# A change to a kernel

A Trainium2 kernel in raw Bass for eight cores. Each change is traced through the code before it is run; then its result is given, and at the end why.

## The inputs

From the reference program:

~~~python
kernel_name = 'mk_prb_d1_jaxref_1024_7d342d'
def setup_inputs(seed: int = 0):
    np.random.seed(seed)
    _w = jnp.asarray
    def _L0_attn_setup():
        import jax, jax.numpy as jnp
        import numpy as np
        _PAIRS = [(0, 1), (0, 2), (0, 3), (1, 2), (1, 3), (2, 3)]
        _J6 = jnp.array([[0, 0, 0, 0, 0, 1], [0, 0, 0, 0, -1, 0], [0, 0, 0, 1, 0, 0], [0, 0, 1, 0, 0, 0], [0, -1, 0, 0, 0, 0], [1, 0, 0, 0, 0, 0]], dtype=jnp.float32)
        _SCALE = 6.0 ** (-0.5)
        def exterior(p1, p2):
            parts = [p1[..., i] * p2[..., j] - p1[..., j] * p2[..., i] for i, j in _PAIRS]
            L = jnp.stack(parts, axis=-1)
            n = jnp.maximum(jnp.linalg.norm(L, axis=-1, keepdims=True), 1e-12)
            return L / n
        key = jax.random.key(seed)
        ks = jax.random.split(key, 9)
        B, T, D, H = (2, 2048, 1024, 16)
        s = D ** (-0.5)
        return {'x': jax.random.normal(ks[0], (B, T, D), dtype=jnp.float32), 'W1_q': jax.random.normal(ks[1], (4 * H, D), dtype=jnp.float32) * s, 'W2_q': jax.random.normal(ks[2], (4 * H, D), dtype=jnp.float32) * s, 'W1_k': jax.random.normal(ks[3], (4 * H, D), dtype=jnp.float32) * s, 'W2_k': jax.random.normal(ks[4], (4 * H, D), dtype=jnp.float32) * s, 'W_v': jax.random.normal(ks[5], (D, D), dtype=jnp.float32) * s, 'b_v': jnp.zeros((D,), dtype=jnp.float32), 'W_out': jax.random.normal(ks[6], (D, D), dtype=jnp.float32) * s, 'b_out': jnp.zeros((D,), dtype=jnp.float32)}
    _L0_attn_in = _L0_attn_setup()
    def _L0_ffn_setup():
        import jax, jax.numpy as jnp
        import numpy as np
        OUT_FEATURES = 512
        IN_FEATURES = 512
        def _unfold_tt(G1, G2):
            W = jnp.einsum('abcd,cefg->abefdg', G1, G2)
            return W.reshape(OUT_FEATURES, IN_FEATURES)
        key = jax.random.key(seed)
        ks = jax.random.split(key, 5)
        std = np.sqrt(2.0 / IN_FEATURES).astype(np.float32)
        x = jax.random.normal(ks[0], (8, 4096, 2 * IN_FEATURES), dtype=jnp.float32)
        G1_R = jax.random.uniform(ks[1], (1, 32, 4, 32), jnp.float32, -std, std)
        G2_R = jax.random.uniform(ks[2], (4, 16, 1, 16), jnp.float32, -std, std)
        G1_I = jax.random.uniform(ks[3], (1, 32, 4, 32), jnp.float32, -std, std)
        G2_I = jax.random.uniform(ks[4], (4, 16, 1, 16), jnp.float32, -std, std)
        bias_real = jnp.zeros((OUT_FEATURES,), jnp.float32)
        bias_imag = jnp.zeros((OUT_FEATURES,), jnp.float32)
        return {'x': x, 'G1_R': G1_R, 'G2_R': G2_R, 'G1_I': G1_I, 'G2_I': G2_I, 'bias_real': bias_real, 'bias_imag': bias_imag}
    _L0_ffn_in = _L0_ffn_setup()
    _d = {
        "L0_attn_x": _L0_attn_in["x"],
        "L0_attn_W1_q": _L0_attn_in["W1_q"],
        "L0_attn_W2_q": _L0_attn_in["W2_q"],
        "L0_attn_W1_k": _L0_attn_in["W1_k"],
        "L0_attn_W2_k": _L0_attn_in["W2_k"],
        "L0_attn_W_v": _L0_attn_in["W_v"],
        "L0_attn_b_v": _L0_attn_in["b_v"],
        "L0_attn_W_out": _L0_attn_in["W_out"],
        "L0_attn_b_out": _L0_attn_in["b_out"],
        "L0_ffn_G1_R": _L0_ffn_in["G1_R"],
        "L0_ffn_G2_R": _L0_ffn_in["G2_R"],
        "L0_ffn_G1_I": _L0_ffn_in["G1_I"],
        "L0_ffn_G2_I": _L0_ffn_in["G2_I"],
        "L0_ffn_bias_real": _L0_ffn_in["bias_real"],
        "L0_ffn_bias_imag": _L0_ffn_in["bias_imag"],
    }
    _x0 = _d["L0_attn_x"]
    _d["L0_attn_x"] = jax.random.normal(jax.random.fold_in(jax.random.key(seed), 1), (32, 2048, 1024), dtype=_x0.dtype)
    del _x0
    return _d
~~~

## The kernel

This version passes the check below.

~~~python
import numpy as np
from collections import deque
from contextlib import ExitStack
import concourse.bass as bass
import concourse.mybir as mybir
from concourse.bass import AP
from concourse.bass_utils import run_bass_kernel_spmd
F32 = mybir.dt.float32
BF16 = mybir.dt.bfloat16
AF = mybir.ActivationFunctionType
OP = mybir.AluOpType
AX = mybir.AxisListType
NB = 4
T = 2048
D = 1024
H = 16
CH = 4
NCH = 4
RING = 20
SCALE = 6.0 ** (-0.5)
LN2 = 0.6931471805599453
COMP = [3, 2, 0, 1]
class Sem:
    def __init__(self, stack, nc, name):
        self.h = stack.enter_context(nc.semaphore(name))
        self.n = 0
        self.had = {}
    def inc(self, instr, k=1):
        instr.then_inc(self.h, k)
        self.n += k
        return self.n
    def wait(self, eng, n):
        if n > self.had.get(id(eng), 0):
            eng.wait_ge(self.h, n)
            self.had[id(eng)] = n
def view(t, off, dims, p0=0, np_=128):
    a = t[:]
    row = a.ap[0][0]
    return AP(a.tensor, a.offset + p0 * row + off, [[row, np_]] + [list(d) for d in dims])
def dview(a, off, dims):
    return AP(a.tensor, a.offset + off, [list(d) for d in dims])
def build(nb=NB):
    nc = bass.Bass("TRN2", target_bir_lowering=False, dynamic_dma_scratch_size=4096)
    def din(name, shape):
        return nc.dram_tensor(name, list(shape), F32, kind="ExternalInput").ap()
    x_d = din("x", [nb * T, D])
    wqk_d = din("wqkT", [D, 256])
    wv_d = din("wvT", [D, D])
    wo_d = din("woP", [D, D])
    bv_d = din("bvP", [128, 8])
    bout_d = din("bout", [D])
    bri_d = din("bri", [D])
    g1_d = din("g1x", [2, 32, 128])
    g2_d = din("g2x", [2, 16, 64])
    tri_d = din("c_tri", [128, 256])
    y_d = nc.dram_tensor("y", [nb * T, D], F32, kind="ExternalOutput").ap()
    st = ExitStack()
    def sb(name, cols, dtype):
        return st.enter_context(nc.sbuf_tensor(name, [128, cols], dtype))
    with st:
        wqk = sb("wqk", 8 * 256, BF16)
        wv = sb("wv", 8 * 1024, BF16)
        wo = sb("wo", 8 * 1024, BF16)
        wr = sb("wr", 4 * 512, BF16)
        wi = sb("wi", 4 * 512, BF16)
        wn = sb("wn", 4 * 512, BF16)
        xnT = [sb(f"xnT{i}", CH * 1024, BF16) for i in range(4)]
        vt = sb("vt", RING * 1024, BF16)
        fk = sb("fk", RING * 512, BF16)
        fq = [sb(f"fq{i}", 4 * 512, BF16) for i in range(2)]
        oT = [sb(f"oT{i}", 8 * 512, BF16) for i in range(2)]
        ex = [sb(f"ex{i}", 4 * 512, BF16) for i in range(3)]
        xst = [sb(f"xst{i}", D, F32) for i in range(3)]
        xb = [sb(f"xb{i}", D, F32) for i in range(2)]
        xnb = [sb(f"xnb{i}", D, BF16) for i in range(2)]
        fpad = sb("fpad", 2 * 1024, BF16)
        qks = sb("qks", 8 * 96, F32)
        ua = sb("ua", 4 * 96, F32)
        ub = sb("ub", 4 * 96, F32)
        n2 = sb("n2", 64, F32)
        rn = sb("rn", 64, F32)
        stat = [sb(f"stat{i}", 16, F32) for i in range(2)]
        rden = sb("rden", 512, F32)
        outb = sb("outb", D, F32)
        tri = sb("tri", 256, BF16)
        ones = sb("ones", 32, BF16)
        cvec = sb("cvec", 2, F32)
        bvs = sb("bvs", 8, F32)
        bvh = sb("bvh", 16, BF16)
        def ps(name, cols):
            return st.enter_context(nc.psum_tensor(name, [128, cols], F32))
        S = ps("S", 2048)
        OA = ps("OA", 512)
        OB = ps("OB", 512)
        DN = ps("DN", 512)
        F = ps("F", 512)
        def sem(name):
            return Sem(st, nc, "sem_" + name)
        tS, vS, sS, gS = sem("t"), sem("v"), sem("s"), sem("g")
        d_wqk, d_wo, d_c = sem("wqk"), sem("wo"), sem("c")
        d_wv = [sem(f"wv{i}") for i in range(2)]
        d_tri, d_g2, d_b = sem("tri"), sem("g2"), sem("b")
        d_x = [sem(f"x{i}") for i in range(3)]
        d_xt = [sem(f"xt{i}") for i in range(2)]
        d_f = sem("f")
        d_xb = [sem(f"xb{i}") for i in range(2)]
        d_y = [sem(f"y{i}") for i in range(2)]
        TE, VE, SE, GE, SY = nc.tensor, nc.vector, nc.scalar, nc.gpsimd, nc.sync
        NT = nb * T // 128
        NC = NT // CH
        f_free = [0]
        x_used = [0, 0, 0]
        xt_in = {}
        xnb_free = [None, None]
        xt_used = {}
        f_in = {}
        fpad_free = [None]
        v_in = {}
        o_in = {}
        o_used = {}
        q_used = [0, 0]
        kv_used = {}
        s_free = [0, 0]
        ex_free = [0, 0, 0]
        acc_free = [0, 0]
        xb_in = [0, 0]
        outb_in = [0]
        ffn_in = [0]
        def wait_for(eng, token):
            if token is not None:
                token[0].wait(eng, token[1])
        ident = tri[:, 128:256]
        d_tri.inc(GE.dma_start(tri[:], tri_d), 16)
        d_wqk.inc(GE.dma_start(view(wqk, 0, [[256, 8], [1, 256]]),
                               dview(wqk_d, 0, [[256, 128], [128 * 256, 8], [1, 256]])), 16)
        for half in range(2):
            for q in range(2):
                d_wv[half].inc(GE.dma_start(view(wv, q * 4096 + half * 512, [[1024, 4], [1, 512]]),
                                            dview(wv_d, q * 512 * 1024 + half * 512,
                                                  [[1024, 128], [128 * 1024, 4], [1, 512]])), 16)
        for q in range(4):
            d_wo.inc(GE.dma_start(view(wo, q * 2048, [[1024, 2], [1, 1024]]),
                                  dview(wo_d, q * 256 * 1024, [[1024, 128], [128 * 1024, 2], [1, 1024]])), 16)
        for i in range(3):
            d_x[i].inc(SY.dma_start(xst[i][:], x_d[i * 128:(i + 1) * 128, :]), 16)
        vS.inc(VE.memset(cvec[:, 0:1], 1e-5))
        vS.inc(VE.memset(cvec[:, 1:2], 20 * LN2))
        vS.inc(VE.memset(ones[:], 1.0))
        vS.inc(VE.memset(fpad[:], 0.0))
        consts = vS.n
        def load_x(t):
            s = t % 3
            if t >= 3:
                vS.wait(SY, x_used[s])
                d_x[s].inc(SY.dma_start(xst[s][:], x_d[t * 128:(t + 1) * 128, :]), 16)
        def ln_stats(t):
            s, q = t % 3, stat[t % 2]
            d_x[s].wait(VE, 16 * (t // 3 + 1))
            vS.inc(VE.bn_stats(q[:, 0:6], xst[s][:, 0:512]))
            vS.inc(VE.bn_stats(q[:, 6:12], xst[s][:, 512:1024]))
            vS.wait(VE, vS.n)
            return vS.inc(VE.bn_aggr(q[:, 12:14], q[:, 0:12]))
        def ln_rstd(t, stats):
            q = stat[t % 2]
            vS.wait(SE, max(stats, consts))
            sS.inc(SE.activation(q[:, 14:15], q[:, 13:14], AF.Ln, bias=cvec[:, 0:1]))
            sS.wait(SE, sS.n)
            return sS.inc(SE.activation(q[:, 15:16], q[:, 14:15], AF.Exp, scale=-0.5))
        def ln_apply(t, rstd, on_pe=False):
            s, q, u = t % 3, stat[t % 2], t % 2
            c = t // CH
            sS.wait(VE, rstd)
            wait_for(VE, xnb_free[u])
            x_used[s] = vS.inc(VE.tensor_scalar(xnb[u][:], xst[s][:], q[:, 12:13], q[:, 15:16],
                                                OP.subtract, OP.mult))
            if on_pe:
                transpose_x(t)
                return
            vS.wait(SY, x_used[s])
            if c >= 4:
                tS.wait(SY, xt_used[c - 4])
            dst = view(xnT[c % 4], (t % CH) * 1024, [[128, 8], [1, 128]])
            xt_in[t] = xnb_free[u] = (d_xt[u], d_xt[u].inc(SY.dma_start_transpose(dst, xnb[u][:]), 16))
        def ln_pieces(t, then):
            got = []
            def apply():
                ln_apply(t, got[1])
                then()
            return [("v", lambda: got.append(ln_stats(t))),
                    ("s", lambda: got.append(ln_rstd(t, got[0]))),
                    ("v", apply)]
        def transpose_pe(p, blocks):
            sS.wait(TE, s_free[p])
            d_tri.wait(TE, 16)
            for k, blk in enumerate(blocks):
                ins = TE.matmul(S[:, p * 1024 + k * 128:p * 1024 + (k + 1) * 128], blk, ident,
                                start=True, stop=True)
            return tS.inc(ins)
        def transpose_x(t):
            p, u = t % 2, t % 2
            vS.wait(TE, x_used[t % 3])
            mm = transpose_pe(p, [xnb[u][:, k * 128:(k + 1) * 128] for k in range(8)])
            xnb_free[u] = (tS, mm)
            tS.wait(SE, mm)
            o = (t % CH) * 1024
            s_free[p] = sS.inc(SE.activation(xnT[t // CH][:, o:o + 1024], S[:, p * 1024:(p + 1) * 1024],
                                             AF.Copy))
            xt_in[t] = (sS, sS.n)
        def transpose_features(t0):
            for j in range(2):
                t, p = t0 + j, j
                mm = transpose_pe(p, [fpad[:, j * 1024 + k * 128:j * 1024 + (k + 1) * 128] for k in range(8)])
                tS.wait(SE, mm)
                sS.inc(SE.activation(view(fq[0], t * 128, [[512, 4], [1, 128]]),
                                     view(S, p * 1024, [[128, 4], [1, 128]]), AF.Copy))
                s_free[p] = sS.inc(SE.activation(fk[:, t * 512:t * 512 + 512],
                                                 S[:, p * 1024 + 512:(p + 1) * 1024], AF.Copy))
            fpad_free[0] = (tS, mm)
            f_in[t0 // 2] = (sS, sS.n)
        def xnT_of(t, kc):
            o = (t % CH) * 1024 + kc * 128
            return xnT[(t // CH) % 4][:, o:o + 128]
        def evicted(n):
            f_free[0] = n
            background()
        def qk_unit(c, p, on_pe=False):
            t0 = c * CH + 2 * p
            d_wqk.wait(TE, 16)
            vS.wait(TE, f_free[0])
            for j in range(2):
                wait_for(TE, xt_in[t0 + j])
                for kc in range(8):
                    ins = TE.matmul(F[:, j * 256:(j + 1) * 256], xnT_of(t0 + j, kc),
                                    wqk[:, kc * 256:(kc + 1) * 256], start=(kc == 0), stop=(kc == 7))
                    if (j, kc) == (1, 7):
                        tS.inc(ins)
                    yield 0.5
            while ext:
                ext.popleft()[1]()
            tS.wait(VE, tS.n)
            vS.inc(VE.tensor_copy(view(qks, 0, [[96, 8], [1, 64]]), view(F, 0, [[64, 8], [1, 64]])))
            n = vS.inc(VE.tensor_copy(view(qks, 64, [[96, 8], [1, 32]]), view(F, 16, [[64, 8], [1, 32]])))
            ext.extend(exterior_pieces(t0, on_pe))
            evicted(n)
        def exterior_pieces(t0, on_pe=False):
            def plane(v, slot, n):
                return view(qks, v * 96 + slot * 16, [[192, 4], [1, n * 16]])
            def plane3(v, slot):
                return view(qks, v * 96 + slot * 16, [[192, 4], [16, 3], [1, 16]])
            def one3(v):
                return view(qks, v * 96, [[192, 4], [0, 3], [1, 16]])
            def first(t, half):
                return view(t, half * 48, [[96, 4], [1, 48]])
            def first3(t, half):
                return view(t, half * 48, [[96, 4], [16, 3], [1, 16]])
            def products():
                vS.wait(VE, f_tok)
                vS.inc(VE.tensor_tensor(first(ua, 0), plane(0, 2, 3), plane(1, 3, 3), OP.mult))
                vS.inc(VE.tensor_tensor(first(ub, 0), plane(0, 3, 3), plane(1, 2, 3), OP.mult))
                vS.inc(VE.tensor_tensor(first3(ua, 1), plane3(0, 1), one3(1), OP.mult))
                vS.inc(VE.tensor_tensor(first3(ub, 1), one3(0), plane3(1, 1), OP.mult))
            def squares():
                vS.wait(VE, vS.n)
                vS.inc(VE.tensor_tensor(ua[:], ua[:], ub[:], OP.subtract))
                vS.wait(VE, vS.n)
                vS.inc(VE.tensor_tensor(ub[:], ua[:], ua[:], OP.mult))
            got = []
            def norms():
                vS.wait(VE, vS.n)
                vS.inc(VE.tensor_reduce(view(n2, 0, [[16, 4], [1, 16]]),
                                        view(ub, 0, [[96, 4], [1, 16], [16, 6]]), AX.X, OP.add))
                vS.wait(VE, vS.n)
                vS.inc(VE.tensor_scalar(n2[:], n2[:], 1e-24, None, OP.max))
                got.append(vS.n)
            def rsqrt():
                vS.wait(SE, max(got[0], consts))
                sS.inc(SE.activation(rn[:], n2[:], AF.Ln, scale=2.0 ** 40))
                sS.wait(SE, sS.n)
                got.append(sS.inc(SE.activation(rn[:], rn[:], AF.Exp, scale=-0.5, bias=cvec[:, 1:2])))
            def scale():
                sS.wait(VE, got[1])
                wait_for(VE, fpad_free[0])
                def heads(off, n):
                    return (view(fpad, off, [[1024, 2], [32, 16], [1, n]]))
                def comps(off, n):
                    return view(ua, off, [[192, 2], [1, 16], [16, n]])
                def rnb(side, n):
                    return view(rn, side * 16, [[32, 2], [1, 16], [0, n]])
                vS.inc(VE.tensor_tensor(heads(0, 6), comps(0, 6), rnb(0, 6), OP.mult))
                vS.inc(VE.tensor_tensor(heads(512, 3), comps(96 + 48, 3), rnb(1, 3), OP.mult))
                vS.inc(VE.tensor_tensor(heads(515, 3), comps(96, 3), rnb(1, 3), OP.mult))
                c = t0 // CH
                if on_pe:
                    vS.wait(TE, vS.n)
                    transpose_features(t0)
                    return
                vS.wait(SY, vS.n)
                tS.wait(SY, q_used[c % 2])
                b = t0 // 16
                if b >= 1:
                    tS.wait(SY, kv_used[b - 1] if t0 % 16 >= CH else kv_used.get(b - 2, 0))
                for j in range(2):
                    t = t0 + j
                    d_f.inc(SY.dma_start_transpose(
                        view(fq[c % 2], (t % CH) * 128, [[512, 4], [1, 128]]),
                        fpad[:, j * 1024:j * 1024 + 512]), 16)
                    d_f.inc(SY.dma_start_transpose(
                        view(fk, (t % RING) * 512, [[128, 4], [1, 128]]),
                        fpad[:, j * 1024 + 512:j * 1024 + 1024]), 16)
                f_in[t0 // 2] = fpad_free[0] = (d_f, d_f.n)
            f_tok = vS.n
            return [("v", products), ("v", squares), ("v", norms), ("s", rsqrt), ("v", scale)]
        def v_unit(t, half):
            wait_for(TE, xt_in[t])
            d_wv[half].wait(TE, 32)
            vS.wait(TE, f_free[0])
            for kc in range(8):
                ins = TE.matmul(F[:], xnT_of(t, kc),
                                wv[:, kc * 1024 + half * 512:kc * 1024 + half * 512 + 512],
                                start=(kc == 0), stop=(kc == 7))
                if kc == 7:
                    tS.inc(ins)
                yield 1.0
            tS.wait(VE, tS.n)
            b = t // 16
            if b >= 1:
                tS.wait(VE, kv_used[b - 1] if t % 16 >= CH else kv_used.get(b - 2, 0))
            if t == 2 * CH:
                gS.wait(VE, ffn_in[0])
            o = (t % RING) * 1024 + half * 512
            v_in[t, half] = vS.inc(VE.tensor_copy(vt[:, o:o + 512], F[:]))
            evicted(v_in[t, half])
        def load_xb(t):
            s = t % 2
            d_y[s].wait(SY, 16 * (t // 2))
            if t < 2:
                vS.wait(SY, outb_in[0])
            d_xb[s].inc(SY.dma_start(xb[s][:], x_d[t * 128:(t + 1) * 128, :]), 16)
            d_xb[s].wait(GE, d_xb[s].n)
            vS.wait(GE, outb_in[0])
            for h in range(2):
                gS.inc(GE.tensor_tensor(xb[s][:, h * 512:(h + 1) * 512], xb[s][:, h * 512:(h + 1) * 512],
                                        outb[:, h * 512:(h + 1) * 512], OP.add))
            xb_in[s] = gS.n
        def out_unit(t, half):
            c, s = t // CH, t % 2
            gS.wait(TE, ffn_in[0])
            vS.wait(TE, f_free[0])
            for kc in range(8):
                w = (wr, wi)[half] if kc < 4 else (wn, wr)[half]
                TE.matmul(F[:], xnT_of(t, kc), w[:, (kc % 4) * 512:(kc % 4) * 512 + 512],
                          start=(kc == 0), stop=False)
                yield 1.0
            vS.wait(TE, o_in[c])
            d_wo.wait(TE, 64)
            for gs in range(8):
                o = gs * 512 + (t % CH) * 128
                ins = TE.matmul(F[:], oT[c % 2][:, o:o + 128],
                                wo[:, gs * 1024 + half * 512:gs * 1024 + half * 512 + 512],
                                start=False, stop=(gs == 7))
                if gs == 7:
                    tS.inc(ins)
                yield 1.0
            tS.wait(VE, tS.n)
            xt_used[c] = o_used[c] = tS.n
            gS.wait(VE, xb_in[s])
            cols = slice(half * 512, half * 512 + 512)
            n = vS.inc(VE.tensor_tensor(xb[s][:, cols], F[:], xb[s][:, cols], OP.add))
            if half == 1:
                vS.wait(SY, vS.n)
                d_y[s].inc(SY.dma_start(y_d[t * 128:(t + 1) * 128, :], xb[s][:]), 16)
                if t + 2 < NT:
                    later.append(lambda: load_xb(t + 2))
            evicted(n)
        def ffn_weights():
            fb = vt[:].bitcast(F32)
            g1o, g2o, to = 8 * 512, 8 * 512 + 1024, 8 * 512 + 1536
            def fview(off, dims):
                return dview(fb, off, [list(fb.ap[0])] + dims)
            for ri in range(2):
                for j in range(4):
                    d_g2.inc(SY.dma_start(fview(g1o + (ri * 4 + j) * 128, [[1, 128]]),
                                          dview(g1_d[ri], j * 8 * 128, [[128, 8], [0, 16], [1, 128]])), 16)
                d_g2.inc(SY.dma_start(fview(g2o + ri * 64, [[1, 64]]),
                                      dview(g2_d[ri], 0, [[0, 8], [64, 16], [1, 64]])), 16)
            d_g2.wait(GE, d_g2.n)
            for ri in range(2):
                for j in range(4):
                    for c in range(4):
                        a = fview(g1o + (ri * 4 + j) * 128 + c * 32, [[1, 32], [0, 16]])
                        b = fview(g2o + ri * 64 + c * 16, [[0, 32], [1, 16]])
                        if c > 0:
                            gS.inc(GE.tensor_tensor(fview(to + 512, [[16, 32], [1, 16]]), a, b, OP.mult))
                            gS.wait(GE, gS.n)
                            dst = fview(to, [[1, 512]]) if c < 3 else (wr, wi)[ri][:, j * 512:(j + 1) * 512]
                            gS.inc(GE.tensor_tensor(dst, fview(to, [[1, 512]]), fview(to + 512, [[1, 512]]),
                                                    OP.add))
                        else:
                            gS.inc(GE.tensor_tensor(fview(to, [[16, 32], [1, 16]]), a, b, OP.mult))
                        gS.wait(GE, gS.n)
            ffn_in[0] = gS.inc(GE.tensor_scalar(wn[:], wi[:], -1.0, None, OP.mult))
        def bias_unit():
            d_c.wait(VE, 16)
            vS.inc(VE.tensor_copy(bvh[:, 0:8], bvs[:]))
            vS.wait(VE, vS.n)
            vS.inc(VE.tensor_tensor(bvh[:, 8:16], bvs[:], bvh[:, 0:8], OP.subtract))
            vS.wait(VE, vS.n)
            vS.inc(VE.tensor_copy(view(vt, 18 * 1024, [[128, 16], [1, 128]]), view(bvh, 0, [[1, 16], [0, 128]])))
            tok = vS.n
            for s, src in enumerate((bout_d, bri_d)):
                d_b.inc(GE.dma_start(xb[s][:], dview(src, 0, [[0, 128], [1, 1024]])), 16)
            d_wo.wait(TE, 64)
            vS.wait(TE, tok)
            for half in range(2):
                vS.wait(TE, f_free[0])
                for k in range(16):
                    ins = TE.matmul(F[:], vt[:, 18 * 1024 + k * 128:18 * 1024 + k * 128 + 128],
                                    wo[:, (k % 8) * 1024 + half * 512:(k % 8) * 1024 + half * 512 + 512],
                                    start=(k == 0), stop=(k == 15))
                    if k == 15:
                        tS.inc(ins)
                    yield 1.0
                cols = slice(half * 512, half * 512 + 512)
                d_b.wait(VE, 32)
                vS.inc(VE.tensor_tensor(outb[:, cols], xb[0][:, cols], xb[1][:, cols], OP.add))
                tS.wait(VE, tS.n)
                vS.wait(VE, vS.n)
                evicted(vS.inc(VE.tensor_tensor(outb[:, cols], F[:], outb[:, cols], OP.add)))
            outb_in[0] = vS.n
            load_xb(0)
            load_xb(1)
        def shape(c, kt):
            return max(kt - 4 * (c % NCH), 0) * 128
        def scores(c, g, kt):
            b, w = c // NCH, c % NCH
            t = 16 * b + kt
            off = shape(c, kt)
            sS.wait(TE, max(s_free))
            wait_for(TE, f_in[max(t // 2, (16 * b + 4 * w + 3) // 2)])
            for m in range(4):
                o = (t % RING) * 512 + g * 128
                ins = TE.matmul(S[:, m * 512 + off:(m + 1) * 512],
                                fk[32 * m:32 * m + 6, o:o + 128],
                                fq[c % 2][32 * m:32 * m + 6, g * 512 + off:(g + 1) * 512],
                                start=True, stop=True, tile_position=(32 * m, 0))
                if m % 2 == 1:
                    tS.inc(ins)
            q_used[c % 2] = tS.n
        def exps(i, c, kt, mm, part):
            off = shape(c, kt)
            m, n = (2 * part, 2) if part is not None else (0, 4)
            tS.wait(SE, mm)
            tS.wait(SE, ex_free[i % 3])
            dims = [[512, n], [1, 512 - off]]
            k = sS.inc(SE.activation(view(ex[i % 3], m * 512 + off, dims),
                                     view(S, m * 512 + off, dims), AF.Exp, scale=SCALE))
            if part in (0, None):
                s_free[0] = k
            if part in (1, None):
                s_free[1] = k
        def mask(i, c, g, kt, tok):
            sS.wait(VE, tok[1])
            d_tri.wait(VE, 16)
            blk = view(ex[i % 3], shape(c, kt), [[512, 4], [1, 128]])
            return (vS, vS.inc(VE.tensor_tensor(blk, blk, view(tri, 0, [[0, 4], [1, 128]]), OP.mult)))
        def sums(i, c, g, kt, tok):
            b, w = c // NCH, c % NCH
            t = 16 * b + kt
            last = 4 * w + 3
            off = shape(c, kt)
            wait_for(TE, tok)
            vS.wait(TE, v_in[t, g // 2])
            if kt == 0:
                vS.wait(TE, acc_free[0])
                sS.wait(TE, acc_free[1])
            e = ex[i % 3]
            for part, acc in enumerate((OA, OB, DN)):
                for m in range(4):
                    o = (t % RING) * 1024 + (4 * g + m) * 64 + part * 32
                    ins = TE.matmul(acc[32 * m:32 * m + 32, off:512],
                                    ones[:, 0:32] if part == 2 else vt[:, o:o + 32],
                                    e[:, m * 512 + off:(m + 1) * 512],
                                    start=(kt == 0), stop=(kt == last), tile_position=(0, 32 * m))
            ex_free[i % 3] = tS.inc(ins)
            if kt == last and g == 3 and w == NCH - 1:
                kv_used[b] = tS.n
        def reciprocals():
            tS.wait(SE, tS.n)
            vS.wait(SE, acc_free[0])
            acc_free[1] = sS.inc(SE.activation(rden[:], DN[:], AF.Ln))
            sS.wait(SE, sS.n)
            return sS.inc(SE.activation(rden[:], rden[:], AF.Exp, scale=-1.0))
        def normalize(c, g, mm, r):
            tS.wait(VE, mm)
            sS.wait(VE, r)
            tS.wait(VE, o_used.get(c - 2, 0))
            for part, acc in enumerate((OA, OB)):
                o = (2 * g + part) * 512
                vS.inc(VE.tensor_tensor(oT[c % 2][:, o:o + 512], acc[:], rden[:], OP.mult))
            acc_free[0] = vS.n
            if g == 3:
                o_in[c] = vS.n
        ext = deque()
        lns = deque()
        later = deque()
        def background():
            lanes = [lane for lane in (ext, lns) if lane]
            for lane in lanes:
                kind, piece = lane.popleft()
                piece()
                if kind == "v":
                    return
        vS.wait(TE, consts)
        d_c.inc(SY.dma_start(bvs[:], bv_d), 16)
        def ln_group(tiles):
            ready = {}
            for k, t in enumerate(tiles):
                ready[t] = ln_rstd(t, ln_stats(t))
                if k > 0:
                    ln_apply(tiles[k - 1], ready[tiles[k - 1]], True)
                    load_x(tiles[k - 1] + 3)
            ln_apply(tiles[-1], ready[tiles[-1]], True)
            load_x(tiles[-1] + 3)
        ln_group(range(CH))
        for p in range(2):
            for _ in qk_unit(0, p, True):
                pass
            while ext:
                ext.popleft()[1]()
        ffn_weights()
        ln_group(range(CH, 2 * CH))
        for half in range(2):
            for t in range(CH):
                for _ in v_unit(t, half):
                    pass
        def chunk_units(c):
            nxt, prev = c + 1, c - 1
            qk = [qk_unit(nxt, p) for p in range(2)] if nxt < NC else []
            vs = [v_unit(nxt * CH + t, h) for t in range(CH) for h in range(2)] if nxt < NC else []
            if c == 0:
                outs = [bias_unit()]
            else:
                outs = [out_unit(prev * CH + t, h) for t in range(CH) for h in range(2)]
            cost = 8.0 * len(qk) + 8.0 * len(vs) + (32.0 if c == 0 else 16.0 * len(outs))
            units = deque()
            if qk:
                units.extend([qk[0], vs[0], vs[1]])
            rest = deque(vs[2:])
            for k, o in enumerate(outs):
                units.append(o)
                if rest:
                    units.append(rest.popleft())
                if k == 1 or len(outs) == 1:
                    units.extend(qk[1:])
            units.extend(rest)
            return units, cost
        pend = deque()
        ends = deque()
        i = 0
        BOUND = 14.0
        def pull(units, state, target):
            while units and state[0] < target:
                try:
                    state[0] += next(units[0])
                except StopIteration:
                    units.popleft()
                    return
        def finish_sums(p):
            sums(*p)
            _, c, g, kt, _ = p
            if kt == 4 * (c % NCH) + 3:
                mm = tS.n
                ends.append((c, g, mm, reciprocals()))
        for c in range(NC):
            w = c % NCH
            units, cost = chunk_units(c)
            if c + 2 < NC:
                for t in range((c + 2) * CH, (c + 3) * CH):
                    lns.extend(ln_pieces(t, lambda t=t: later.append(lambda: load_x(t + 3)) if t + 3 < NT else None))
            nk = 4 * w + 4
            steps = [(g, kt) for g in range(4) for kt in range(nk)]
            per = (cost - 4 * BOUND) / (len(steps) - 4)
            state, target = [0.0], 0.0
            for k, (g, kt) in enumerate(steps):
                quota = BOUND if kt == 1 else per
                scores(c, g, kt)
                mm = tS.n
                whole = shape(c, kt) >= 256
                exps(i, c, kt, mm if whole else mm - 1, None if whole else 0)
                if pend and pend[-1][3] >= 4 * (pend[-1][1] % NCH):
                    p = pend.pop()
                    pend.append(p[:4] + (mask(*p),))
                if quota > 9.0 and k >= 2:
                    pull(units, state, target + 0.4 * quota)
                if len(pend) == 2:
                    finish_sums(pend.popleft())
                if not whole:
                    exps(i, c, kt, mm, 1)
                pend.append((i, c, g, kt, (sS, sS.n)))
                target += quota
                if ends and c < NC - 1:
                    pull(units, state, target - 0.3 * quota)
                while ends:
                    normalize(*ends.popleft())
                pull(units, state, target)
                if later and k % 2 == 1:
                    later.popleft()()
                i += 1
            while units:
                pull(units, state, 1e9)
            for lane in (ext, lns):
                while lane:
                    lane.popleft()[1]()
            while later:
                later.popleft()()
        p = pend.pop()
        pend.append(p[:4] + (mask(*p),))
        while pend:
            finish_sums(pend.popleft())
        while ends:
            normalize(*ends.popleft())
        for t in range(CH):
            for half in range(2):
                for _ in out_unit((NC - 1) * CH + t, half):
                    pass
            while later:
                later.popleft()()
        for s in range(2):
            d_y[s].wait(SY, d_y[s].n)
    return nc
def kernel(L0_attn_x, L0_attn_W1_q, L0_attn_W2_q, L0_attn_W1_k, L0_attn_W2_k,
           L0_attn_W_v, L0_attn_b_v, L0_attn_W_out, L0_attn_b_out,
           L0_ffn_G1_R, L0_ffn_G2_R, L0_ffn_G1_I, L0_ffn_G2_I,
           L0_ffn_bias_real, L0_ffn_bias_imag):
    def f32(a):
        return np.asarray(a, dtype=np.float32)
    x = np.ascontiguousarray(f32(L0_attn_x))
    sides = [(f32(L0_attn_W1_q), f32(L0_attn_W2_q)), (f32(L0_attn_W1_k), f32(L0_attn_W2_k))]
    cols = [m.reshape(H, 4, D)[:, i, :] for side in sides for m in side for i in COMP]
    wqkT = np.ascontiguousarray(np.concatenate(cols, axis=0).T)
    wvT = np.ascontiguousarray(f32(L0_attn_W_v).T)
    feat = np.array([(4 * g + m) * 64 + s * 32 + d
                     for g in range(4) for s in range(2) for m in range(4) for d in range(32)])
    woP = np.ascontiguousarray(f32(L0_attn_W_out).T[feat])
    bvP = np.ascontiguousarray(f32(L0_attn_b_v)[feat].reshape(8, 128).T)
    bout = np.ascontiguousarray(f32(L0_attn_b_out))
    bri = np.concatenate([f32(L0_ffn_bias_real), f32(L0_ffn_bias_imag)])
    g1x = np.stack([np.ascontiguousarray(f32(a)[0].transpose(2, 1, 0).reshape(32, 128))
                    for a in (L0_ffn_G1_R, L0_ffn_G1_I)])
    g2x = np.stack([np.ascontiguousarray(f32(a)[:, :, 0, :].transpose(2, 0, 1).reshape(16, 64))
                    for a in (L0_ffn_G2_R, L0_ffn_G2_I)])
    c_tri = np.concatenate([(np.arange(128)[None, :] >= np.arange(128)[:, None]).astype(np.float32),
                            np.eye(128, dtype=np.float32)], axis=1)
    shared = dict(wqkT=wqkT, wvT=wvT, woP=woP, bvP=bvP, bout=bout, bri=bri, g1x=g1x, g2x=g2x, c_tri=c_tri)
    nc = build(NB)
    in_maps = []
    for core in range(8):
        m = dict(shared)
        m["x"] = np.ascontiguousarray(x[core * NB:(core + 1) * NB].reshape(NB * T, D))
        in_maps.append(m)
    res = run_bass_kernel_spmd(nc, in_maps, core_ids=list(range(8)))
    return np.concatenate([np.asarray(r["y"], dtype=np.float32).reshape(NB, T, D) for r in res.results], axis=0)
~~~

## The check

Each version is built for the chip and then run in the instruction-level simulator with its race detector on. The run must end, and the outputs must be finite and agree with the reference within bounds. A version can fail by a data race, a semaphore race, a deadlock, NaN or inf, wrong values, a read of memory that it has not written, or a refusal by the build. The simulator fills memory that was never written with NaN and refuses most reads of bytes that still belong to an earlier tile.

## Change 1, to the kernel above

~~~diff
--- before.py
+++ after.py
@@ -143,6 +143,17 @@
                                   dview(wo_d, q * 256 * 1024, [[1024, 128], [128 * 1024, 2], [1, 1024]])), 16)
         for i in range(3):
             d_x[i].inc(SY.dma_start(xst[i][:], x_d[i * 128:(i + 1) * 128, :]), 16)
+        fb = vt[:].bitcast(F32)
+        G1O, G2O, TERM = 8 * 512, 8 * 512 + 1024, 8 * 512 + 1536
+        def fview(off, dims):
+            return dview(fb, off, [list(fb.ap[0])] + dims)
+        for ri in range(2):
+            for j in range(4):
+                d_g2.inc(SY.dma_start(fview(G1O + (ri * 4 + j) * 128, [[1, 128]]),
+                                      dview(g1_d[ri], j * 8 * 128, [[128, 8], [0, 16], [1, 128]])), 16)
+            d_g2.inc(SY.dma_start(fview(G2O + ri * 64, [[1, 64]]),
+                                  dview(g2_d[ri], 0, [[0, 8], [64, 16], [1, 64]])), 16)
+        d_c.inc(SY.dma_start(bvs[:], bv_d), 16)
         vS.inc(VE.memset(cvec[:, 0:1], 1e-5))
         vS.inc(VE.memset(cvec[:, 1:2], 20 * LN2))
         vS.inc(VE.memset(ones[:], 1.0))
@@ -181,14 +192,6 @@
                 tS.wait(SY, xt_used[c - 4])
             dst = view(xnT[c % 4], (t % CH) * 1024, [[128, 8], [1, 128]])
             xt_in[t] = xnb_free[u] = (d_xt[u], d_xt[u].inc(SY.dma_start_transpose(dst, xnb[u][:]), 16))
-        def ln_pieces(t, then):
-            got = []
-            def apply():
-                ln_apply(t, got[1])
-                then()
-            return [("v", lambda: got.append(ln_stats(t))),
-                    ("s", lambda: got.append(ln_rstd(t, got[0]))),
-                    ("v", apply)]
         def transpose_pe(p, blocks):
             sS.wait(TE, s_free[p])
             d_tri.wait(TE, 16)
@@ -236,7 +239,7 @@
                         tS.inc(ins)
                     yield 0.5
             while ext:
-                ext.popleft()[1]()
+                ext.popleft()()
             tS.wait(VE, tS.n)
             vS.inc(VE.tensor_copy(view(qks, 0, [[96, 8], [1, 64]]), view(F, 0, [[64, 8], [1, 64]])))
             n = vS.inc(VE.tensor_copy(view(qks, 64, [[96, 8], [1, 32]]), view(F, 16, [[64, 8], [1, 32]])))
@@ -309,7 +312,12 @@
                         fpad[:, j * 1024 + 512:j * 1024 + 1024]), 16)
                 f_in[t0 // 2] = fpad_free[0] = (d_f, d_f.n)
             f_tok = vS.n
-            return [("v", products), ("v", squares), ("v", norms), ("s", rsqrt), ("v", scale)]
+            def on_dve(piece):
+                def run():
+                    piece()
+                    return True
+                return run
+            return [on_dve(products), on_dve(squares), on_dve(norms), rsqrt, on_dve(scale)]
         def v_unit(t, half):
             wait_for(TE, xt_in[t])
             d_wv[half].wait(TE, 32)
@@ -373,30 +381,20 @@
                     later.append(lambda: load_xb(t + 2))
             evicted(n)
         def ffn_weights():
-            fb = vt[:].bitcast(F32)
-            g1o, g2o, to = 8 * 512, 8 * 512 + 1024, 8 * 512 + 1536
-            def fview(off, dims):
-                return dview(fb, off, [list(fb.ap[0])] + dims)
-            for ri in range(2):
-                for j in range(4):
-                    d_g2.inc(SY.dma_start(fview(g1o + (ri * 4 + j) * 128, [[1, 128]]),
-                                          dview(g1_d[ri], j * 8 * 128, [[128, 8], [0, 16], [1, 128]])), 16)
-                d_g2.inc(SY.dma_start(fview(g2o + ri * 64, [[1, 64]]),
-                                      dview(g2_d[ri], 0, [[0, 8], [64, 16], [1, 64]])), 16)
             d_g2.wait(GE, d_g2.n)
             for ri in range(2):
                 for j in range(4):
                     for c in range(4):
-                        a = fview(g1o + (ri * 4 + j) * 128 + c * 32, [[1, 32], [0, 16]])
-                        b = fview(g2o + ri * 64 + c * 16, [[0, 32], [1, 16]])
+                        a = fview(G1O + (ri * 4 + j) * 128 + c * 32, [[1, 32], [0, 16]])
+                        b = fview(G2O + ri * 64 + c * 16, [[0, 32], [1, 16]])
                         if c > 0:
-                            gS.inc(GE.tensor_tensor(fview(to + 512, [[16, 32], [1, 16]]), a, b, OP.mult))
+                            gS.inc(GE.tensor_tensor(fview(TERM + 512, [[16, 32], [1, 16]]), a, b, OP.mult))
                             gS.wait(GE, gS.n)
-                            dst = fview(to, [[1, 512]]) if c < 3 else (wr, wi)[ri][:, j * 512:(j + 1) * 512]
-                            gS.inc(GE.tensor_tensor(dst, fview(to, [[1, 512]]), fview(to + 512, [[1, 512]]),
+                            dst = fview(TERM, [[1, 512]]) if c < 3 else (wr, wi)[ri][:, j * 512:(j + 1) * 512]
+                            gS.inc(GE.tensor_tensor(dst, fview(TERM, [[1, 512]]), fview(TERM + 512, [[1, 512]]),
                                                     OP.add))
                         else:
-                            gS.inc(GE.tensor_tensor(fview(to, [[16, 32], [1, 16]]), a, b, OP.mult))
+                            gS.inc(GE.tensor_tensor(fview(TERM, [[16, 32], [1, 16]]), a, b, OP.mult))
                         gS.wait(GE, gS.n)
             ffn_in[0] = gS.inc(GE.tensor_scalar(wn[:], wi[:], -1.0, None, OP.mult))
         def bias_unit():
@@ -408,7 +406,7 @@
             vS.inc(VE.tensor_copy(view(vt, 18 * 1024, [[128, 16], [1, 128]]), view(bvh, 0, [[1, 16], [0, 128]])))
             tok = vS.n
             for s, src in enumerate((bout_d, bri_d)):
-                d_b.inc(GE.dma_start(xb[s][:], dview(src, 0, [[0, 128], [1, 1024]])), 16)
+                d_b.inc(SY.dma_start(xb[s][:], dview(src, 0, [[0, 128], [1, 1024]])), 16)
             d_wo.wait(TE, 64)
             vS.wait(TE, tok)
             for half in range(2):
@@ -431,33 +429,28 @@
             load_xb(1)
         def shape(c, kt):
             return max(kt - 4 * (c % NCH), 0) * 128
-        def scores(c, g, kt):
+        def span(c, kt, half):
+            return max(shape(c, kt), 256 * half), 256 * half + 256
+        def scores(i, c, g, kt, half):
+            lo, hi = span(c, kt, half)
+            if lo >= hi:
+                return
             b, w = c // NCH, c % NCH
             t = 16 * b + kt
-            off = shape(c, kt)
-            sS.wait(TE, max(s_free))
+            sS.wait(TE, s_free[half])
             wait_for(TE, f_in[max(t // 2, (16 * b + 4 * w + 3) // 2)])
             for m in range(4):
                 o = (t % RING) * 512 + g * 128
-                ins = TE.matmul(S[:, m * 512 + off:(m + 1) * 512],
+                ins = TE.matmul(S[:, m * 512 + lo:m * 512 + hi],
                                 fk[32 * m:32 * m + 6, o:o + 128],
-                                fq[c % 2][32 * m:32 * m + 6, g * 512 + off:(g + 1) * 512],
+                                fq[c % 2][32 * m:32 * m + 6, g * 512 + lo:g * 512 + hi],
                                 start=True, stop=True, tile_position=(32 * m, 0))
-                if m % 2 == 1:
-                    tS.inc(ins)
-            q_used[c % 2] = tS.n
-        def exps(i, c, kt, mm, part):
-            off = shape(c, kt)
-            m, n = (2 * part, 2) if part is not None else (0, 4)
-            tS.wait(SE, mm)
+            q_used[c % 2] = tS.inc(ins)
+            tS.wait(SE, tS.n)
             tS.wait(SE, ex_free[i % 3])
-            dims = [[512, n], [1, 512 - off]]
-            k = sS.inc(SE.activation(view(ex[i % 3], m * 512 + off, dims),
-                                     view(S, m * 512 + off, dims), AF.Exp, scale=SCALE))
-            if part in (0, None):
-                s_free[0] = k
-            if part in (1, None):
-                s_free[1] = k
+            dims = [[512, 4], [1, hi - lo]]
+            s_free[half] = sS.inc(SE.activation(view(ex[i % 3], lo, dims), view(S, lo, dims),
+                                                AF.Exp, scale=SCALE))
         def mask(i, c, g, kt, tok):
             sS.wait(VE, tok[1])
             d_tri.wait(VE, 16)
@@ -503,61 +496,80 @@
         ext = deque()
         lns = deque()
         later = deque()
+        pieces_at_once = [1]
         def background():
-            lanes = [lane for lane in (ext, lns) if lane]
-            for lane in lanes:
-                kind, piece = lane.popleft()
-                piece()
-                if kind == "v":
-                    return
+            for _ in range(pieces_at_once[0]):
+                for lane in [lane for lane in (ext, lns) if lane]:
+                    if lane.popleft()():
+                        break
+        def ln_pipeline(tiles, on_pe=False):
+            stats, rstd = {}, {}
+            tiles = list(tiles)
+            def first(t):
+                def piece():
+                    stats[t] = ln_stats(t)
+                    return True
+                return piece
+            def second(t, follower):
+                def piece():
+                    rstd[t] = ln_rstd(t, stats[t])
+                    if follower is not None:
+                        stats[follower] = ln_stats(follower)
+                    return follower is not None
+                return piece
+            def third(t):
+                def piece():
+                    ln_apply(t, rstd[t], on_pe)
+                    if t + 3 < NT:
+                        if on_pe:
+                            load_x(t + 3)
+                        else:
+                            later.append(lambda: load_x(t + 3))
+                    return True
+                return piece
+            out = [first(tiles[0])]
+            for t, follower in zip(tiles, tiles[1:] + [None]):
+                out += [second(t, follower), third(t)]
+            return out
         vS.wait(TE, consts)
-        d_c.inc(SY.dma_start(bvs[:], bv_d), 16)
-        def ln_group(tiles):
-            ready = {}
-            for k, t in enumerate(tiles):
-                ready[t] = ln_rstd(t, ln_stats(t))
-                if k > 0:
-                    ln_apply(tiles[k - 1], ready[tiles[k - 1]], True)
-                    load_x(tiles[k - 1] + 3)
-            ln_apply(tiles[-1], ready[tiles[-1]], True)
-            load_x(tiles[-1] + 3)
-        ln_group(range(CH))
+        ffn_weights()
+        for piece in ln_pipeline(range(CH), True):
+            piece()
         for p in range(2):
             for _ in qk_unit(0, p, True):
                 pass
             while ext:
-                ext.popleft()[1]()
-        ffn_weights()
-        ln_group(range(CH, 2 * CH))
+                ext.popleft()()
+        lns.extend(ln_pipeline(range(CH, 2 * CH), True))
         for half in range(2):
             for t in range(CH):
                 for _ in v_unit(t, half):
                     pass
+        while lns:
+            lns.popleft()()
         def chunk_units(c):
             nxt, prev = c + 1, c - 1
             qk = [qk_unit(nxt, p) for p in range(2)] if nxt < NC else []
-            vs = [v_unit(nxt * CH + t, h) for t in range(CH) for h in range(2)] if nxt < NC else []
+            vs = deque(v_unit(nxt * CH + t, h) for t in range(CH) for h in range(2)) if nxt < NC else deque()
+            outs = deque(out_unit(prev * CH + t, h) for t in range(CH) for h in range(2)) if c else deque()
+            cost = 8.0 * len(qk) + 8.0 * len(vs) + 16.0 * len(outs) + (32.0 if c == 0 else 0.0)
+            units = deque()
             if c == 0:
-                outs = [bias_unit()]
+                units.extend([qk[0], *[vs.popleft() for _ in range(4)], qk[1], *vs, bias_unit()])
+            elif not qk:
+                units.extend(outs)
             else:
-                outs = [out_unit(prev * CH + t, h) for t in range(CH) for h in range(2)]
-            cost = 8.0 * len(qk) + 8.0 * len(vs) + (32.0 if c == 0 else 16.0 * len(outs))
-            units = deque()
-            if qk:
-                units.extend([qk[0], vs[0], vs[1]])
-            rest = deque(vs[2:])
-            for k, o in enumerate(outs):
-                units.append(o)
-                if rest:
-                    units.append(rest.popleft())
-                if k == 1 or len(outs) == 1:
-                    units.extend(qk[1:])
-            units.extend(rest)
+                units.extend([qk[0], vs.popleft(), vs.popleft()])
+                while outs:
+                    units.append(outs.popleft())
+                    if vs:
+                        units.append(vs.popleft())
+                    if len(outs) == 6:
+                        units.append(qk[1])
             return units, cost
         pend = deque()
         ends = deque()
         i = 0
-        BOUND = 14.0
         def pull(units, state, target):
             while units and state[0] < target:
                 try:
@@ -571,35 +583,42 @@
             if kt == 4 * (c % NCH) + 3:
                 mm = tS.n
                 ends.append((c, g, mm, reciprocals()))
+        def quotas(c, steps, cost):
+            def of(kt):
+                return (512 - shape(c, kt)) / 512
+            act = [of(kt) * 1.72 + 0.17 * (2 if of(kt) > 0.5 else 1) + (1.2 if kt == 1 else 0.0)
+                   for _, kt in steps]
+            pe = [4 * of(kt) + 2.0 for _, kt in steps]
+            least = [12.0 if kt == 1 else 0.0 for _, kt in steps]
+            low, high = 0.0, 100.0
+            for _ in range(60):
+                r = (low + high) / 2
+                q = [max(x, r * a - p) for a, p, x in zip(act, pe, least)]
+                low, high = (r, high) if sum(q) < cost else (low, r)
+            return q
         for c in range(NC):
             w = c % NCH
             units, cost = chunk_units(c)
+            pieces_at_once[0] = 2 if c == 0 else 1
             if c + 2 < NC:
-                for t in range((c + 2) * CH, (c + 3) * CH):
-                    lns.extend(ln_pieces(t, lambda t=t: later.append(lambda: load_x(t + 3)) if t + 3 < NT else None))
-            nk = 4 * w + 4
-            steps = [(g, kt) for g in range(4) for kt in range(nk)]
-            per = (cost - 4 * BOUND) / (len(steps) - 4)
+                lns.extend(ln_pipeline(range((c + 2) * CH, (c + 3) * CH)))
+            steps = [(g, kt) for g in range(4) for kt in range(4 * w + 4)]
+            quota = quotas(c, steps, cost)
             state, target = [0.0], 0.0
             for k, (g, kt) in enumerate(steps):
-                quota = BOUND if kt == 1 else per
-                scores(c, g, kt)
-                mm = tS.n
-                whole = shape(c, kt) >= 256
-                exps(i, c, kt, mm if whole else mm - 1, None if whole else 0)
+                scores(i, c, g, kt, 0)
+                if len(pend) == 2:
+                    finish_sums(pend.popleft())
+                if quota[k] > 9.0 and k >= 2:
+                    pull(units, state, target + 0.45 * quota[k])
+                scores(i, c, g, kt, 1)
                 if pend and pend[-1][3] >= 4 * (pend[-1][1] % NCH):
                     p = pend.pop()
                     pend.append(p[:4] + (mask(*p),))
-                if quota > 9.0 and k >= 2:
-                    pull(units, state, target + 0.4 * quota)
-                if len(pend) == 2:
-                    finish_sums(pend.popleft())
-                if not whole:
-                    exps(i, c, kt, mm, 1)
                 pend.append((i, c, g, kt, (sS, sS.n)))
-                target += quota
+                target += quota[k]
                 if ends and c < NC - 1:
-                    pull(units, state, target - 0.3 * quota)
+                    pull(units, state, target - 0.3 * quota[k])
                 while ends:
                     normalize(*ends.popleft())
                 pull(units, state, target)
@@ -610,7 +629,7 @@
                 pull(units, state, 1e9)
             for lane in (ext, lns):
                 while lane:
-                    lane.popleft()[1]()
+                    lane.popleft()()
             while later:
                 later.popleft()()
         p = pend.pop()
~~~

### Trace

1. The diff, in order.
 - The FFN factor loads move up the SY queue to right behind the three `x` loads, and the `bvs` load now follows them (`d_g2`, `d_c`; `vt` as F32 from column 4096).
 - `ln_pieces` goes and `ln_pipeline` comes later (`stat`, `xst`, `xnb`, `lns`).
 - `ext` pieces become bare callables returning True for DVE work.
 - `ffn_weights` keeps only its GpSimd arithmetic and is called earlier.
 - `bias_unit` loads `xb` from SY instead of GE (`d_b`).
 - `scores` and `exps` merge: the split is now by query columns (0-255, 256-511) of all four S banks, guarded by `s_free[half]`.
 - `background` can run two pieces (`pieces_at_once`).
 - The prologue interleaves `lns` for tiles 4..7 with `v_unit`.
 - `chunk_units`, `quotas` and the main loop are reordered.

2. FFN staging. `vt` has 20*1024 BF16 columns, or 10240 F32. G1 takes 4096..5119, G2 5120..5247 and the terms 5632..6655, which is BF16 columns 8192..13311, ring slots 8 to 12. Prologue `v_unit` calls write slots 0..3 and chunk 0 writes slots 4..7. The first writer of slot 8 is `v_unit(8, 0)`, which has `if t == 2 * CH: gS.wait(VE, ffn_in[0])`. `d_g2` receives 10 increments of 16, all issued before `d_g2.wait(GE, d_g2.n)` asks for 160. The bias staging uses slots 18 and 19, clear of slot 12. This place closes.

3. `bvs` and `xb`. `d_c` gets 16 once and `bias_unit` waits for 16. The two `xb` loads on SY have no earlier user; `d_b.wait(VE, 32)` covers both. `load_xb(0)` overwrites `xb[0]` only after `vS.wait(SY, outb_in[0])`, which follows the VE reads. Closed.

4. `ln_pipeline` over tiles 4..7 gives nine pieces: first(4), second(4), third(4), second(5), third(5), second(6), third(6), second(7), third(7). `second(4)` also writes `stat[1]` for tile 5, while tile 4 uses `stat[0]`. `second(5)` writes `stat[0]` for tile 6 after `third(4)` read it on VE; `bn_stats` touches columns 0..11, which that apply does not read. `bn_aggr`, which rewrites 12:14, is behind `vS.wait(VE, vS.n)`. ScalarE's read of column 13 was already awaited by `sS.wait(VE, rstd)`. Closed.

5. Could statistics of tile t be emitted before its load, with SY blocked ahead of that load? Tile 11's load is deferred after `third(8)`, and its statistics sit in `second(10)`. Chunk 0 has 112 cost over 16 steps, so each eviction, about 8 cost, is roughly a step. `ext` takes most background slots after `qk[0]`. `third(8)` falls near the fourth eviction, and `third(10)`, whose SY transpose would block, comes only after the sixth, which refills `ext`. `later` is popped on every odd k, so the load should be issued in between. This is estimated, not counted exactly; no cycle is shown.

6. The S geometry. S has 2048 F32 columns, so bank m holds columns m*512..m*512+511. In the old form part 0 read banks 0 and 1 after their matmuls while PE wrote banks 2 and 3, and the next `scores` began with `sS.wait(TE, max(s_free))`. In the new form each half touches all four banks: half 0 writes `S[:, m*512 : m*512+256]`, half 1 `S[:, m*512+256 : m*512+512]`. Each row tile m keeps its own bank, so two row tiles never meet in one.

7. Step 0 of chunk 0 by hand. `scores(0, 0, 0, 0, 0)` writes columns 0..255 of every bank, then issues the ScalarE Exp that reads them. `pend` is empty, and k = 0 prevents the early pull. `scores(..., 1)` follows with only `sS.wait(TE, s_free[1])`, a count set before the half 0 Exp. The `f_in` count is older too. So PE may write columns 256..511 of bank 0 while ScalarE reads columns 0..255 of bank 0, on the same partitions. The Trainium skill's PSUM page says two engines in one bank and quadrant collide even at disjoint columns, with error status and wrong read data.

8. Does something in a middle step order it? At k = 8, between the halves come `sums` for step i-2, with `wait_for(TE, tok)` on that older step's Exp, and perhaps a pull, whose waits are on `vS` for F or on input tokens. None needs this step's half 0 Exp. Half 0 of step i+1 likewise waits for `s_free[0]`, while the half 1 Exp of step i can still be reading the same banks. The conflict recurs through the kernel.

9. Is there also an overlap in actual bytes? The prologue transposes share these flags with a different meaning: `transpose_x(t)` uses p = t % 2, writes `S[:, p*1024:(p+1)*1024]`, and stores its copy's count in `s_free[p]`. There `s_free[0]` guards banks 0 and 1, and `s_free[1]` guards banks 2 and 3.

10. The last prologue trips: eight `v_unit` calls run eight `lns` pieces, and `while lns` runs third(7). Tile 6 set `s_free[0]`; tile 7 sets `s_free[1]` to the ScalarE copy reading S columns 1024..2047. That copy waits for the transposes (`tS.wait(SE, mm)`) and reads afterwards.

11. TE's next instructions are those of `scores(0, 0, 0, 0, 0)`. Its wait is `sS.wait(TE, s_free[0])`, tile 6's copy. `f_in[max(0, 3 // 2)]` is `f_in[1]`, an earlier ScalarE count. Neither covers tile 7's copy. For m = 2 the matmul then writes S columns 1024..1279, and for m = 3 columns 1536..1791, both inside what the copy reads. Nothing makes PE wait for it, so this is a write-after-read race on identical bytes. It could put scores into `xnT[1]`. The old `max(s_free)` covered exactly this.

12. Are the other uses of S earlier? Between transposes, `transpose_pe` waits for its own `s_free[p]` and each p owns two whole banks, so the prologue by itself is consistent. The half flags first mix with it at step 0.

13. The remaining places. For `shape` 256 or 384, `span(c, kt, 0)` has lo >= hi and returns; half 1 starts at 256 or 384 and covers all valid columns. `ex` is masked over 128 columns at `shape`, after the token taken following both halves. `ex_free[i % 3]` gates both Exps. `q_used` takes the later count. The output and V units still wait for F and their inputs. These close.

14. Ranking. The first fault met is the unordered overwrite of S columns 1024..1279 and 1536..1791 by the first score matmuls while tile 7's copy reads banks 2 and 3. It lacks an ordering on every schedule. Next comes the PE against ScalarE bank conflict of steps 7 and 8. Wrong values would only be a consequence. The forecast is a data race reported at the start of chunk 0.

Verdict before the run: it fails with a data race (chance of passing: 4 in 100).

### Result

The version failed with a data race.

~~~text
PsumBankConflict: PSUM bank conflict (core 0): Activation READ(S) and the earlier PE WRITE(S) both use PSUM bank 2, partitions 0-31, and nothing orders them: the earlier instruction is PE instruction #195 and engine Activation is only synchronized with PE instructions through #192.
Prior Instruction I-607 :  PE Matmult out=[dt.float32@S_set+1024:[[2048, 128], [1, 256]]] in=[dt.bfloat16@fq0_set+131072:[[2048, 6], [1, 256]], dt.bfloat16@fk_set+655360:[[10240, 6], [1, 128]]] start_tensor_calc=True stop_tensor_calc=True tile_size=(32, 128) tile_position=(64, 0) 
Current Instruction I-601 : ACT Activation out=[dt.bfloat16@xnT1_set+3072:[[4096, 128], [1, 1024]]] in=[dt.float32@S_set+1024:[[2048, 128], [1, 1024]], 0, 1, 0] func=ActivationFunctionType.Copy  update:S[sem_s]++1
  F
~~~

## Trying a fix

Step 11 found this fault: Activation I-601 is tile 7's copy, reading 1024 columns from S+1024; PE I-607 is the m = 2 score matmul at S+1024. Activation is synchronized through #192, not #195. Steps 7 and 8 show the same slip on later steps; each half must own two banks.

~~~diff
--- before.py
+++ after.py
@@ -430,25 +430,22 @@
         def shape(c, kt):
             return max(kt - 4 * (c % NCH), 0) * 128
-        def span(c, kt, half):
-            return max(shape(c, kt), 256 * half), 256 * half + 256
         def scores(i, c, g, kt, half):
-            lo, hi = span(c, kt, half)
-            if lo >= hi:
-                return
+            off = shape(c, kt)
             b, w = c // NCH, c % NCH
             t = 16 * b + kt
             sS.wait(TE, s_free[half])
             wait_for(TE, f_in[max(t // 2, (16 * b + 4 * w + 3) // 2)])
-            for m in range(4):
+            for m in range(2 * half, 2 * half + 2):
                 o = (t % RING) * 512 + g * 128
-                ins = TE.matmul(S[:, m * 512 + lo:m * 512 + hi],
+                ins = TE.matmul(S[:, m * 512 + off:(m + 1) * 512],
                                 fk[32 * m:32 * m + 6, o:o + 128],
-                                fq[c % 2][32 * m:32 * m + 6, g * 512 + lo:g * 512 + hi],
+                                fq[c % 2][32 * m:32 * m + 6, g * 512 + off:(g + 1) * 512],
                                 start=True, stop=True, tile_position=(32 * m, 0))
             q_used[c % 2] = tS.inc(ins)
             tS.wait(SE, tS.n)
             tS.wait(SE, ex_free[i % 3])
-            dims = [[512, 4], [1, hi - lo]]
-            s_free[half] = sS.inc(SE.activation(view(ex[i % 3], lo, dims), view(S, lo, dims),
+            dims = [[512, 2], [1, 512 - off]]
+            o = half * 1024 + off
+            s_free[half] = sS.inc(SE.activation(view(ex[i % 3], o, dims), view(S, o, dims),
                                                 AF.Exp, scale=SCALE))
         def mask(i, c, g, kt, tok):
~~~

Half 0 now owns banks 0 and 1, half 1 banks 2 and 3, as in `transpose_pe`, so `s_free[half]` covers the last ScalarE read of the banks rewritten; each row tile keeps its bank. Short blocks now take two Exps, both before the token. The main risk is a fault hidden in the reordered queues, such as tile 11's load; recounted, chunk 0 issues it at k = 5, before `third(10)`. Chance of passing: 84 in 100.

The patched version passed the check.

The patched version passed the check; it was not run on a chip. The patch cures the fault and keeps two separately guarded halves, but gives up the split by query columns and the single Exp for short blocks. "each half must own two banks" is too strong, since waiting for both counts would also order them. Step 7 treats chunk 0's step 0, not "later steps". `quotas` still counts one Exp for short blocks, which affects emission order alone.

## Why change 1 failed

The rule that decides the case is in the message and in the Trainium skill's PSUM page: two engines in one bank and quadrant must be ordered. Before the change `max(s_free)` held the scores behind both prologue copies. A chip can be harmed too (not run): that page measures the collision as an error with wrong read data, and by the code a score written before the copy reads would enter `xnT[1]`.

The trace in hindsight. The forecast before the run was right, and steps 9 to 11 decided it.

Step 8 has one false statement: at k = 8 the wait in `sums` is not "on that older step's Exp". Every chunk 0 step is masked, so `tok` is the `vS` count of its mask, which itself waited for the Exp. The conclusion stands, since neither covers the current step's Exp.

Step 5 rested on an estimate. The failing run left it open; the patched version keeps the same costs and quotas, and its run ended without a deadlock.

The second fault, in steps 7 and 8, lay in the failing code but was not reported. The patched version does not have it: its two halves use disjoint banks.

To carry over. When a change re-cuts a PSUM buffer (here from bank pairs to column halves) but keeps the array of release counts, check every earlier user that sets those counts, the prologue's last one included, and check that accesses of different engines which nothing orders never share a bank and quadrant.
